# Final transpose-and-store phase recut from eight 512-token halves into sixteen 256-token quarters, with output DMAs issued from the ScalarE queue

A Trainium2 kernel in raw Bass, reviewed for correctness before it was run.

## The reference

~~~python
import numpy as np
import jax
import jax.numpy as jnp
def _softmax(x, axis=-1):
    return jax.nn.softmax(x, axis=axis)
def _gelu(x):
    return jax.nn.gelu(x, approximate=True)
def _silu(x):
    return jax.nn.silu(x)
def _sigmoid(x):
    return jax.nn.sigmoid(x)
def _layernorm(x, axis=-1, eps=1e-05):
    m = jnp.mean(x, axis=axis, keepdims=True)
    v = jnp.var(x, axis=axis, keepdims=True)
    return (x - m) / jnp.sqrt(v + eps)
def _scatter_add(tgt, idx, src, axis=0):
    return tgt.at[idx].add(src)
def _segment_sum(src, seg, n):
    return jax.ops.segment_sum(src, seg, n)
kernel_name = 'mk_conv_attn_hybrid_d2_conv_nchw512_r2_e1adaa'
def setup_inputs(seed: int=0):
    np.random.seed(seed)
    _w = jnp.asarray
    def _rec_inputs():
        import jax
        import jax.numpy as jnp
        _gk = jax.random.key(seed)
        x = 7.22e-05 + 1 * jax.random.normal(jax.random.fold_in(_gk, 1), (4, 256, 32, 32), jnp.float32)
        return x
    x = _rec_inputs()
    def _L0_conv_setup():
        import jax, jax.numpy as jnp
        import numpy as np
        B, C, H, W = (4, 256, 32, 32)
        IC = C // 2
        EPS = 1e-05
        def _conv1x1(x, w, b=None):
            y = jnp.einsum('bchw,oc->bohw', x, w)
            if b is not None:
                y = y + b[None, :, None, None]
            return y
        key = jax.random.key(seed)
        ks = jax.random.split(key, 20)
        rn = lambda i, sh, s=0.02: jax.random.normal(ks[i], sh, jnp.float32) * s
        return {'xA': jax.random.normal(ks[0], (B, C, H, W), jnp.float32), 'wk': rn(1, (IC, C)), 'bk': rn(2, (IC,)), 'wv': rn(3, (IC, C)), 'bv': rn(4, (IC,)), 'wq': rn(5, (IC, C)), 'bq': rn(6, (IC,)), 'wwg': rn(7, (IC, IC)), 'bn1_g': jnp.ones((IC,), jnp.float32), 'bn1_b': rn(8, (IC,)), 'bn1_m': rn(9, (IC,)), 'bn1_v': jax.random.uniform(ks[10], (IC,), jnp.float32, 0.5, 1.5), 'wout': rn(11, (C, IC)), 'bout': rn(12, (C,)), 'bn2_g': jnp.ones((C,), jnp.float32), 'bn2_b': rn(13, (C,)), 'bn2_m': rn(14, (C,)), 'bn2_v': jax.random.uniform(ks[15], (C,), jnp.float32, 0.5, 1.5)}
    _L0_conv_all = _L0_conv_setup()
    _L0_conv_in = {k: v for k, v in _L0_conv_all.items() if k in ('wk', 'bk', 'wv', 'bv', 'wq', 'bq', 'wwg', 'bn1_g', 'bn1_b', 'bn1_m', 'bn1_v', 'wout', 'bout', 'bn2_g', 'bn2_b', 'bn2_m', 'bn2_v')}
    del _L0_conv_all
    def _L1_attn_setup():
        import jax, jax.numpy as jnp
        import numpy as np
        DIM = 256
        HEADS = 8
        B, N = (4, 1024)
        key = jax.random.key(seed)
        k1, k2, k3 = jax.random.split(key, 3)
        x = jax.random.normal(k1, (B, N, DIM), dtype=jnp.float32)
        w_qkv = jax.random.normal(k2, (DIM, 3 * DIM), dtype=jnp.float32) * DIM ** (-0.5)
        w_out = jax.random.normal(k3, (DIM, DIM), dtype=jnp.float32) * DIM ** (-0.5)
        b_out = jnp.zeros((DIM,), dtype=jnp.float32)
        return {'x': x, 'w_qkv': w_qkv, 'w_out': w_out, 'b_out': b_out}
    _L1_attn_all = _L1_attn_setup()
    _L1_attn_in = {k: v for k, v in _L1_attn_all.items() if k in ('w_qkv', 'w_out', 'b_out')}
    del _L1_attn_all
    def _L1_ffn_setup():
        import jax, jax.numpy as jnp
        import numpy as np
        NUM_EXPERTS = 8
        TOP_K = 2
        key = jax.random.key(seed)
        ks = jax.random.split(key, 6)
        d, h, E = (256, 1024, NUM_EXPERTS)
        s = 0.02
        return {'x': jax.random.normal(ks[0], (4, 2048, d), dtype=jnp.float32), 'Wr': jax.random.normal(ks[1], (d, E), dtype=jnp.float32) * s, 'W1': jax.random.normal(ks[2], (E, d, h), dtype=jnp.float32) * s, 'b1': jax.random.normal(ks[3], (E, h), dtype=jnp.float32) * s, 'W2': jax.random.normal(ks[4], (E, h, d), dtype=jnp.float32) * s, 'b2': jax.random.normal(ks[5], (E, d), dtype=jnp.float32) * s}
    _L1_ffn_all = _L1_ffn_setup()
    _L1_ffn_in = {k: v for k, v in _L1_ffn_all.items() if k in ('Wr', 'W1', 'b1', 'W2', 'b2')}
    del _L1_ffn_all
    return {'x': x, 'L0_conv_wk': _L0_conv_in['wk'], 'L0_conv_bk': _L0_conv_in['bk'], 'L0_conv_wv': _L0_conv_in['wv'], 'L0_conv_bv': _L0_conv_in['bv'], 'L0_conv_wq': _L0_conv_in['wq'], 'L0_conv_bq': _L0_conv_in['bq'], 'L0_conv_wwg': _L0_conv_in['wwg'], 'L0_conv_bn1_g': _L0_conv_in['bn1_g'], 'L0_conv_bn1_b': _L0_conv_in['bn1_b'], 'L0_conv_bn1_m': _L0_conv_in['bn1_m'], 'L0_conv_bn1_v': _L0_conv_in['bn1_v'], 'L0_conv_wout': _L0_conv_in['wout'], 'L0_conv_bout': _L0_conv_in['bout'], 'L0_conv_bn2_g': _L0_conv_in['bn2_g'], 'L0_conv_bn2_b': _L0_conv_in['bn2_b'], 'L0_conv_bn2_m': _L0_conv_in['bn2_m'], 'L0_conv_bn2_v': _L0_conv_in['bn2_v'], 'L1_attn_w_qkv': _L1_attn_in['w_qkv'], 'L1_attn_w_out': _L1_attn_in['w_out'], 'L1_attn_b_out': _L1_attn_in['b_out'], 'L1_ffn_Wr': _L1_ffn_in['Wr'], 'L1_ffn_W1': _L1_ffn_in['W1'], 'L1_ffn_b1': _L1_ffn_in['b1'], 'L1_ffn_W2': _L1_ffn_in['W2'], 'L1_ffn_b2': _L1_ffn_in['b2']}
def reference(x, L0_conv_wk, L0_conv_bk, L0_conv_wv, L0_conv_bv, L0_conv_wq, L0_conv_bq, L0_conv_wwg, L0_conv_bn1_g, L0_conv_bn1_b, L0_conv_bn1_m, L0_conv_bn1_v, L0_conv_wout, L0_conv_bout, L0_conv_bn2_g, L0_conv_bn2_b, L0_conv_bn2_m, L0_conv_bn2_v, L1_attn_w_qkv, L1_attn_w_out, L1_attn_b_out, L1_ffn_Wr, L1_ffn_W1, L1_ffn_b1, L1_ffn_W2, L1_ffn_b2):
    import jax
    import jax.numpy as jnp
    def _L0_conv_ref(xA, wk, bk, wv, bv, wq, bq, wwg, bn1_g, bn1_b, bn1_m, bn1_v, wout, bout, bn2_g, bn2_b, bn2_m, bn2_v):
        import jax, jax.numpy as jnp
        import numpy as np
        B, C, H, W = (4, 256, 32, 32)
        IC = C // 2
        EPS = 1e-05
        def _conv1x1(x, w, b=None):
            y = jnp.einsum('bchw,oc->bohw', x, w)
            if b is not None:
                y = y + b[None, :, None, None]
            return y
        b, c, h, w = xA.shape
        n = h * w
        k = _conv1x1(xA, wk, bk).reshape(b, IC, n)
        v = _conv1x1(xA, wv, bv).reshape(b, IC, n)
        q = _conv1x1(xA, wq, bq).reshape(b, IC, n)
        attn = jax.nn.softmax(jnp.einsum('bcn,bcm->bnm', v, q), axis=2)
        av = jnp.einsum('bcn,bnm->bcm', k, attn)
        avw = jnp.einsum('oc,bcn->bon', wwg, av)
        scale1 = bn1_g / jnp.sqrt(bn1_v + EPS)
        avw = (avw - bn1_m[None, :, None]) * scale1[None, :, None] + bn1_b[None, :, None]
        avw = avw.reshape(b, IC, h, w)
        o = _conv1x1(avw, wout, bout)
        scale2 = bn2_g / jnp.sqrt(bn2_v + EPS)
        o = (o - bn2_m[None, :, None, None]) * scale2[None, :, None, None] + bn2_b[None, :, None, None]
        return jax.nn.relu(o + xA)
    def _L1_attn_ref(x, w_qkv, w_out, b_out):
        import jax, jax.numpy as jnp
        import numpy as np
        DIM = 256
        HEADS = 8
        B, N = (4, 1024)
        b, n, dim = x.shape
        h = HEADS
        d = dim // h
        scale = dim ** (-0.5)
        qkv = x @ w_qkv
        qkv = qkv.reshape(b, n, 3, h, d).transpose(2, 0, 3, 1, 4)
        q, k, v = (qkv[0], qkv[1], qkv[2])
        dots = jnp.einsum('bhid,bhjd->bhij', q, k) * scale
        attn = jax.nn.softmax(dots, axis=-1)
        out = jnp.einsum('bhij,bhjd->bhid', attn, v)
        out = out.transpose(0, 2, 1, 3).reshape(b, n, dim)
        return out @ w_out + b_out
    def _L1_ffn_ref(x, Wr, W1, b1, W2, b2):
        import jax, jax.numpy as jnp
        import numpy as np
        NUM_EXPERTS = 8
        TOP_K = 2
        B, S, D = x.shape
        E = Wr.shape[1]
        flat = x.reshape(B * S, D)
        logits = flat @ Wr
        top_vals, top_idx = jax.lax.top_k(logits, TOP_K)
        top_w = jax.nn.softmax(top_vals, axis=-1)
        N = flat.shape[0]
        gates = jnp.zeros((N, E), dtype=flat.dtype).at[jnp.arange(N)[:, None], top_idx].add(top_w)
        out = jnp.zeros_like(flat)
        for e in range(E):
            hdn = jax.nn.gelu(flat @ W1[e] + b1[e], approximate=False)
            y = hdn @ W2[e] + b2[e]
            out = out + gates[:, e:e + 1] * y
        return out.reshape(B, S, D)
    def _gn(v, G=32, eps=1e-05):
        B_, C_, H_, W_ = v.shape
        g = v.reshape(B_, G, C_ // G, H_, W_)
        m = jnp.mean(g, axis=(2, 3, 4), keepdims=True)
        s = jnp.var(g, axis=(2, 3, 4), keepdims=True)
        return ((g - m) / jnp.sqrt(s + eps)).reshape(v.shape)
    def _ln_c(v, eps=1e-06):
        m = jnp.mean(v, axis=1, keepdims=True)
        s = jnp.var(v, axis=1, keepdims=True)
        return (v - m) / jnp.sqrt(s + eps)
    def _ln_t(v, eps=1e-05):
        m = jnp.mean(v, axis=-1, keepdims=True)
        s = jnp.var(v, axis=-1, keepdims=True)
        return (v - m) / jnp.sqrt(s + eps)
    def _to_tokens(v):
        B_, C_, H_, W_ = v.shape
        return v.reshape(B_, C_, H_ * W_).transpose(0, 2, 1)
    def _from_tokens(t, like):
        B_, C_, H_, W_ = like.shape
        return t.transpose(0, 2, 1).reshape(B_, C_, H_, W_)
    x = _L0_conv_ref(x, L0_conv_wk, L0_conv_bk, L0_conv_wv, L0_conv_bv, L0_conv_wq, L0_conv_bq, L0_conv_wwg, L0_conv_bn1_g, L0_conv_bn1_b, L0_conv_bn1_m, L0_conv_bn1_v, L0_conv_wout, L0_conv_bout, L0_conv_bn2_g, L0_conv_bn2_b, L0_conv_bn2_m, L0_conv_bn2_v)
    t = _to_tokens(x)
    t = t + _L1_attn_ref(_ln_t(t), L1_attn_w_qkv, L1_attn_w_out, L1_attn_b_out)
    t = t + _L1_ffn_ref(_ln_t(t), L1_ffn_Wr, L1_ffn_W1, L1_ffn_b1, L1_ffn_W2, L1_ffn_b2)
    x = _from_tokens(t, x)
    return x
_drawn_inputs = setup_inputs
def setup_inputs(seed=0):
    import zlib
    import numpy as np
    out = dict(_drawn_inputs(seed))
    spreads = {'L0_conv_bn1_g': (1.0, 0.6), 'L0_conv_bn2_g': (1.0, 0.6), 'L1_attn_b_out': (0.0, 0.1)}
    factors = {'L0_conv_wk': 8.0,
     'L0_conv_bk': 8.0,
     'L0_conv_wv': 8.0,
     'L0_conv_bv': 8.0,
     'L0_conv_wq': 8.0,
     'L0_conv_bq': 64.0,
     'L0_conv_wwg': 8.0,
     'L0_conv_bn1_b': 4.557,
     'L0_conv_bn1_m': 3.99,
     'L0_conv_bn1_v': 8.0,
     'L0_conv_wout': 4.014,
     'L0_conv_bn2_v': 5.229,
     'L1_ffn_b1': 7.943,
     'L1_ffn_b2': 2.81,
     'L0_conv_bout': 5.237,
     'L0_conv_bn2_b': 3.449,
     'L0_conv_bn2_m': 4.976}
    for name, (base, spread) in spreads.items():
        noise = np.random.default_rng([zlib.crc32(name.encode()), seed]).standard_normal(out[name].shape)
        drawn = base * np.exp(spread * noise) if base else spread * noise
        out[name] = jnp.asarray(drawn.astype(out[name].dtype))
    for name, factor in factors.items():
        out[name] = (out[name] * factor).astype(out[name].dtype)
    return out
~~~

## The kernel before

This version passed the check below.

Parts that the change does not touch are left out, as marked.

~~~python
from contextlib import ExitStack
import concourse.bass as bass
from concourse import mybir
F32 = mybir.dt.float32
F16 = mybir.dt.float16
I32 = mybir.dt.int32
ALU = mybir.AluOpType
ACT = mybir.ActivationFunctionType
X_AXIS = mybir.AxisListType.X
P = 128
B, C, N = 4, 256, 1024
CC = C // P
NT = N // P
HALF = 512
IC = 128
HEADS, D = 8, 32
GH = 4
GROUPS = HEADS // GH
QK_ROWS = 3 * D
E, HID = 8, 1024
HC = HID // P
TT = 256
PAIRS, SINGLES = 31, 9
assert (PAIRS - 1) % 6 == 0 and 2 * PAIRS + SINGLES >= (2 * B * N) // P + E - 1 and SINGLES > E and PAIRS % 2
TILES = PAIRS + SINGLES
WHOLE = B * 8 - 2
EARLY_MAX = (2 * (B - 1) * N - E * (TT - 1)) // TT
REGION = B * N + TT
TABLE = TILES
LOADS = 7
VECTORS = 13
WSCALE = 64.0
MSCALE = 64.0
WE = 8192
BIG = 3.0e38
EPS = 1e-5
LOAD_GROUP = 16 * 7
LOAD_MAX = 16 * 2
QN = 256
UNITS = GROUPS * N // QN
STEPS = 4 * UNITS
LEAD = 7
LAG = 2
LATE = 3
DUMP = 2304
LISTS = 6
EARLY = 8
PROJECT_AT, STATS_AT = (2, 3, 4, 6, 7, 8, 10, 11), (3, 4, 5, 7, 8, 9, 11, 12)
VAR_AT, SD_AT, RSTD_AT = 13, 14, 15
NORM_AT, HIGH_AT = (16, 17, 19, 20, 22, 23, 25, 26), (18, 21, 24, 27)
PICK_AT, RANK_AT, PLACE_AT = (13, 14, 15, 16, 17), 18, (18, 19, 20)
GEXP_AT, GATE_AT = 18, 20
SCATTER_AT = tuple(range(21, 29))
LAST_PIECES = (0, 4, 7, 10, 13, 16)
COUNT_AT, EARLY_AT = 21, (21, 22, 23, 24, 25, 26, 27)
assert EARLY == E and EARLY <= EARLY_MAX
DIRECT = tuple(range(13, 29))
BATCH_SLOTS = UNITS + NT + 1
FIRST_SLOTS = 1 + UNITS
ROW = 2 * C
WIDE = C + E
FREE = 1
PLACES = ("tk_made st_res1 pv_made fT_made st_v st_res0 rT_kept_v "
          "hs_kept st_out0 st_out1 st_out2 st_out3 f_kept qhi_kept qlo_kept vt_kept_a vt_kept_v idx_kept "
          "nrm_kept sum_kept y_kept f_out st_q0 st_q1 y_made y_out late_on")
def max_groups(t, first, last):
    if first and t < 4:
        return [4 + 2 * t + n for n in range(1 if t == 3 else 2)]
    return [] if last and t + LEAD >= STEPS else [t + LEAD]
def group_place(n):
    unit, i, k = n // 4, n // 2 % 2, n % 2
    return unit // 4 % 2, unit % 4 * QN + i * P, k
def direct(n):
    return n // STEPS > 0 and n % STEPS in DIRECT
def pairs_through(n):
    return sum(not direct(m) for m in range(n + 1))
def rows_loaded(t):
    wide = sum(m < PAIRS for m in range(t % 2, t + 1, 2))
    return 32 * wide + 16 * ((t // 2 + 1) - wide)
def row_unit(t, first, last):
    if first and t < 4:
        return 1 if t == 2 else None
    return t // 4 + 1 if t % 4 == 1 and not (last and t // 4 + 1 == UNITS) else None
def hybrid_block(nc, x, wk, bk, wv, bv, wq, bq, wwg, bn1_g, bn1_b, bn1_m, bn1_v, wout, bout,
                 bn2_g, bn2_b, bn2_m, bn2_v, w_qkv, w_out, b_out, wr, w1, b1, w2, b2, out):
    ctx = ExitStack()
    def sem(name):
        return ctx.enter_context(nc.semaphore(name))
    def scratch(name, shape, dt):
        return nc.dram_tensor(name, shape, dt, kind="Internal").ap()
    q_hi_d, q_lo_d = scratch("q_hi_d", (B * C, N), F16), scratch("q_lo_d", (B * C, N), F16)
    k_hi_d, k_lo_d = scratch("k_hi_d", (B * C, N), F16), scratch("k_lo_d", (B * C, N), F16)
    v_d = scratch("v_d", (B * N, C), F32)
    res0_d = scratch("res0_d", (B * N, C), F32)
    res1_d = scratch("res1_d", (B * N + DUMP, C), F32)
    list_d = scratch("list_d", (E * REGION + TT, 3), I32)
    rows_d = scratch("rows_d", (B * N, ROW), F16)
    inv_d = scratch("inv_d", (2, GH, QN), F32)
    late_d = scratch("late_d", (P, LATE * WE), F16)
    with ctx:
        def sb(name, shape, dt):
            return ctx.enter_context(nc.sbuf_tensor(name, shape, dt))
        WB = sb("WB", [P, E, WE], F16)
        WORK = sb("WORK", [P, 17664], F32)
        PP = [ctx.enter_context(nc.psum_tensor(f"PP{i}", [P, 2 * HALF], F32)) for i in range(4)]
# ... lines 106 to 149 left out
        QV = take(2048)
        qc, vc = [QV[:, i * N:(i + 1) * N].bitcast(F16).rearrange("p (s n) -> p s n", s=2) for i in range(2)]
        kT = take(1024)
        PA = take(3072)
        prob = [PA[:, i * N:(i + 1) * N] for i in range(3)]
        SPARE = WB[:, E - LATE - 1].bitcast(F32)
        prob.append(SPARE[:, 2 * N:3 * N])
        planes = "p (c n) -> p c n"
        XB = [X0, SPARE[:, 0:2 * N].rearrange(planes, c=CC), X0,
# ... lines 159 to 163 left out
        VT = tok
        QS = take(2048)
# ... lines 166 to 186 left out
        QP = take(4096).bitcast(F16).rearrange("p (u h n) -> p u h n", u=2, h=GH)
        VV = [take(1024).rearrange("p (j d) -> p j d", j=NT)]
        KP = [None, take(2048).bitcast(F16).rearrange(stacked, h=GH)]
        OS = take(2048).rearrange("p (g n) -> p g n", g=GROUPS)
# ... lines 191 to 194 left out
        TABLE_AT = o[0] - CC * WIDE
        rows = word_view(17664 - NT * ROW // 2, NT * ROW // 2).bitcast(F16)\
            .rearrange("p (t s c) -> p t s c", t=NT, s=2)
        LATEW = WB[:, E - LATE:E, :].rearrange("p e n -> p (e n)")
        PR = [word[:, at:at + 8 * QN].rearrange("p (j h n) -> p j h n", j=2, h=GH) for word, at in
              ((WB[:, E - 3].bitcast(F32), 0), (WB[:, E - 3].bitcast(F32), 8 * QN), (WB[:, E - 2].bitcast(F32), 0))]
        PS = [WB[:, E - 2].bitcast(F32)[:, at:at + 4 * QN].rearrange("p (h n) -> p h n", h=GH)
              for at in (8 * QN, 12 * QN)]
        QM = WB[:, E - 1, 0:2 * N].rearrange("p (u n) -> p u n", u=2)
        KM = WB[:, E - 1, 2 * N:4 * N].rearrange("p (u n) -> p u n", u=2)
        AV = WB[:, E - 1, 4 * N:4 * N + 8 * QN].bitcast(F32).rearrange("p (u n) -> p u n", u=2)
# ... lines 206 to 208 left out
        XS = [take(ROW) for _ in range(2)]
# ... lines 210 to 214 left out
        TB = take(1024)
        b2b = take(2048).rearrange("p (e c) -> p e c", e=E)
        take(2048)
        hs.append(take(2048).bitcast(F16).rearrange(split_f16, s=2, k=HC))
        ysb = [take(512).rearrange("p (a c) -> p a c", a=2) for _ in range(2)]
        assert o[0] <= TABLE_AT
        o[0] = TABLE_AT + CC * WIDE
        TC = take(752)
        MAIN = PAIRS - EARLY
        cmp = TB[:, 0:MAIN * E].rearrange("p (s e) -> p s e", s=MAIN)
        over = TB[:, 248:504].rearrange("p (w k e) -> p w k e", w=2, e=E)
        cnt, lists, incl = TC[:, 0:8], TC[:, 8:16], TC[:, 16:24]
        thr = TC[:, 32:48]
        seq, seqc = TC[:, 48:88], TC[:, 88:128]
        te, tk = TC[:, 128:168], TC[:, 168:208]
        one8, step8, two4 = TC[:, 208:216], TC[:, 216:224], TC[:, 224:228]
        near9, far9, less9, more9 = [TC[:, 228 + 72 * i:300 + 72 * i].rearrange("p (s e) -> p s e", s=SINGLES)
                                     for i in range(4)]
        two9 = TC[:, 516:552].rearrange("p (s e) -> p s e", s=SINGLES)
        tile_need = TC[:, 516:524].bitcast(I32)
        tile_e, tile_row = TC[:, 552:552 + TABLE].bitcast(I32), TC[:, 592:592 + TABLE].bitcast(I32)
        q9, far_q, twos, side, near_e, near_row, far_e, far_row, is_near = [
            TC[:, 632 + SINGLES * i:632 + SINGLES * (i + 1)] for i in range(9)]
        ups, odd, incl1, cut = [TC[:, 713 + E * i:713 + E * (i + 1)] for i in range(4)]
        last_odd = TC[:, 745:746]
        spare, to_spare = TB[:, 504:504 + TABLE], TB[:, 544:544 + TABLE]
        seq8 = TC[:, 24:32]
        over8, cmp8, full8 = [TC[:, 228 + 72 * i:292 + 72 * i].rearrange("p (s e) -> p s e", e=E) for i in range(3)]
        cnt3, full, excl, in_cap, ex_cap, e8, prev8, k8, e8_row = [TC[:, 444 + E * i:452 + E * i] for i in range(9)]
        PHASE_C = o[0]
        o[0] = 0
        tf = [take(1024).rearrange("p (t c) -> p t c", t=4) for _ in range(2 * B)]
        ob = [take(1024).rearrange("p (c n) -> p c n", c=CC) for _ in range(4)]
        assert 17664 - NT * ROW // 2 >= PHASE_C
        SCORES = [PP[0][:, 0:HALF], PP[0][:, HALF:2 * HALF], PP[1][:, 0:HALF]]
        WEIGHED = PP[1][:, HALF:2 * HALF]
        TURNED = ((PP[1], (6, 7)), (PP[3], (3, 4, 5)), (PP[2], (0, 1, 2)))
        def turned_tokens(g):
            bank, of = TURNED[g]
            return bank[:, :].rearrange("p (c n) -> p c n", c=CC)[:, :, 0:len(of) * (P + E)]\
                .rearrange("p c (t n) -> p t c n", t=len(of)), slice(of[0], of[-1] + 1)
        def slots_before(b, first):
            return FIRST_SLOTS - UNITS if first else b * BATCH_SLOTS + (FIRST_SLOTS - BATCH_SLOTS)
        FINAL_SLOTS = FIRST_SLOTS + (B - 1) * BATCH_SLOTS
        def slot_bank(before, k):
            odd = before % 2 if isinstance(before, int) else FIRST_SLOTS % 2
            return PP[2][:, (odd + k) % 2 * HALF:((odd + k) % 2 + 1) * HALF]
        def hidden_bank(k):
            return PP[k // 2 % 2][:, (k % 2) * HALF:(k % 2) * HALF + TT]
        def turned_bank(u):
            return PP[3][:, u * HALF:(u + 1) * HALF].bitcast(F16)
        S = {}
        def s(name):
            if name not in S:
                S[name] = sem(name)
            return S[name]
        for name in ("ld_qv ld_vec wqv_kept q_low v_low ld_w ld_x0 ld_x1 ld_y0 ld_y1 bst_kept pool_const pe_prep dve_prep act_prep "
                     "q_made v_made k_made q_kept v_kept k_kept sc_made max_kept exp_kept ks_kept "
                     "av_made y1_kept cv_made cv_kept x1_kept tk_made tk_kept_a stat_kept "
                     "sd_kept ln_kept lnT_made lnT_kept_a lnT_kept_v qk_made qhi_kept qlo_kept vt_made "
                     "vt_kept_a vt_kept_v res0_kept st_res0 st_v st_q0 st_q1 "
                     "ld_stage0 ld_stage1 split_hi split_lo st_last "
# ... lines 277 to 281 left out
                     "y_made y_kept st_y0 st_y1 y_out tile_on f_kept "
                     "fT_made f_out st_out0 st_out1 st_out2 st_out3 kone_kept scatter_on t1_free gather_on lb_made wrc_kept wT_made wT_kept wp_made wp_kept "
                     "early_kept gate_kept ld_p0 ld_p1 ld_p2 late_on nrm_last cnt_kept ld_f0 ld_f1 ld_f2 ld_f3 ld_f4 ld_f5 ld_f6 ld_f7 st_rows ld_l0 ld_l1 ld_l2 ld_l3 ld_l4 ld_l5 ones_kept").split():
            s(name)
# ... lines 286 to 288 left out
        BA = 30
        @block.sync
        def _(sp):
# ... lines 292 to 376 left out
            def store_res1(tail, n):
                sp.wait_ge(s("stat1_kept"), n)
                sp.dma_start(res1_d[bass.ds(tail * N, N), :].rearrange("(t p) c -> p t c", p=P), t1)\
                  .then_inc(s("st_res1"), 16)
            def store_rows(tail, n):
# ... lines 382 to 443 left out
            def load_list(t):
# ... lines 445 to 448 left out
                sp.dma_start(lb[:, t % LISTS, 0:2 if wide else 1],
                             list_d[bass.ds(r, TT if wide else P), :].rearrange("(a p) n -> p a n", p=P))\
                  .then_inc(s(f"ld_l{t % LISTS}"), 16)
            sp.wait_ge(s("early_kept"), 1)
            sp.wait_ge(s("st_list"), 16 * 2 * NT * (B - 1))
            for t in range(LISTS):
                load_list(t)
            store_res1(B - 1, B)
            sp.wait_ge(s("ld_p0"), 16)
            sp.sem_inc(s("late_on"), 1)
            sp.dma_start(b2b, b2.rearrange("(o e) c -> o e c", o=1).broadcast_to((P, E, C)))\
              .then_inc(s("ld_b2"), 16)
            for k in (1, 2):
                sp.wait_ge(s(f"ld_p{k}"), 16)
                sp.sem_inc(s("late_on"), 1)
            for t in range(LISTS, EARLY):
                load_list(t)
            store_rows(B - 1, B)
            sp.wait_ge(s("st_res1"), FREE + 16 * B)
            sp.wait_ge(s("st_rows"), 16 * B)
            sp.wait_ge(s("ld_nm"), 32 * UNITS * B)
            sp.wait_ge(s("st_list"), 16 * 2 * NT * B)
            sp.wait_ge(s("table_kept"), 1)
            for t in range(EARLY, PAIRS):
                load_list(t)
            sp.wait_ge(s("singles_kept"), 1)
            for t in range(PAIRS, TILES):
                load_list(t)
            ov = out.rearrange("b (c p) h w -> b p c (h w)", p=P)
            sp.wait_ge(s("y_out"), FREE + TILES)
            for h in range(2 * B):
                sp.dma_start(tf[h], res1_d[h * HALF:(h + 1) * HALF, :].rearrange("(t p) c -> p t c", p=P))\
                  .then_inc(s(f"ld_f{h}"), 16)
            for h in range(2 * B):
                sp.wait_ge(s("f_out"), FREE + h + 1)
                sp.dma_start(ov[h // 2, :, :, (h % 2) * HALF:(h % 2 + 1) * HALF], ob[h % 4])\
                  .then_inc(s(f"st_out{h % 4}"), 16)
            for u in range(4):
                sp.wait_ge(s(f"st_out{u}"), FREE + 16 * (2 * B // 4))
        @block.gpsimd
        def _(pool):
            def one_where(m, op, base):
                pool.affine_select(out=m[:, :], in_=m[:, :], compare_op=op, fill=1.0, base=base,
                                   pattern=[[-1, P]], channel_multiplier=1)
            for m in (identf, ident16, below16):
                pool.memset(m[:, :], 0.0)
            pool.memset(ones16[:, :], 1.0)
            pool.memset(onesf[:, :], 1.0)
            pool.drain()
            one_where(identf, ALU.not_equal, 0)
            one_where(ident16, ALU.not_equal, 0)
            one_where(below16, ALU.is_ge, 0)
            for e in range(E):
                pool.memset(w8[:, e:e + 1], float(E - e))
                pool.memset(ebase[:, e:e + 1], float(REGION * e))
            pool.iota(meta[:, :, :, 0], pattern=[[P, B * NT], [0, 2]], base=0, channel_multiplier=1)
            pool.iota(meta[:, :, :, 1], pattern=[[P, B * NT], [0, 2]], base=0, channel_multiplier=1)
            pool.drain()
            pool.sem_inc(s("pool_const"), 1)
            parts = []
            for e in list(range(E - LATE, E)) + list(range(E - LATE)):
                for c in range(CC):
                    parts.append((e, w1[e].rearrange("(c p) n -> p c n", p=P)[:, c, :], c * HID, CC * HID))
                for c in range(2):
                    src = w2[e].rearrange("(k p) n -> p k n", p=P)[:, c * 4:c * 4 + 4, :]
                    parts.append((e, src, 2 * CC * HID + c * HID, HC * C))
            def load_part(i):
                dst = stage[:, i % 2, :]
# ... lines 517 to 522 left out
            pool.iota(fill[:, :, 0], pattern=[[0, per]], base=0, channel_multiplier=0)
            pool.iota(fill[:, :, 1], pattern=[[1, per]], base=B * N, channel_multiplier=per - TT)
            pool.memset(fill[:, :, 2], 0)
            pool.drain()
            pool.dma_start(list_d[0:E * REGION, :].rearrange("(p j) n -> p j n", p=P), fill).then_inc(s("st_zero"), 16)
            pool.dma_start(list_d[E * REGION:, :].rearrange("(o j) n -> o j n", o=1), fill[0:1, 0:TT])\
                .then_inc(s("st_zero"), 16)
            for i, (e, _, at, gap) in enumerate(parts):
# ... lines 531 to 544 left out
            pool.drain()
            for k in range(B * N // TT):
                pool.memset(thr[:, k:k + 1], float(TT * k))
            pool.iota(seq.bitcast(I32), pattern=[[1, TABLE]], base=0, channel_multiplier=0)
            for k in range(4):
# ... lines 550 to 605 left out
            def store_output(t):
# ... lines 607 to 609 left out
                for a in range(2 if wide else 1):
                    pool.indirect_dma_start(
                        res1_d[:, :], bass.IndirectOffsetOnAxis(ap=lb[:, t % LISTS, a, 1:2], axis=0),
                        ysb[u][:, a], None, compute_op=ALU.add).then_inc(s(f"st_y{u}"), 16)
            def output_landed(t):
# ... lines 615 to 635 left out
        def _(act):
# ... lines 637 to 652 left out
            def split_weights(b, i):
# ... lines 654 to 657 left out
                hi = WB[:, bass.ds(e, 1), at:at + HID].rearrange("p o n -> p (o n)")
                act.activation(hi, w, ACT.Copy, scale=WSCALE)
                act.activation(w, w, ACT.Copy, scale=WSCALE).then_inc(s("split_hi"), 1)
            def tokens(b, last):
                for i in range(NT):
# ... lines 663 to 675 left out
                for g in (1, 0, 2):
# ... lines 677 to 679 left out
                    else:
                        act.wait_ge(s("bst_kept"), b * 2 + (1 if g == 0 else 2))
                    act.activation(tok[:, of].rearrange("p t (c n) -> p t c n", c=CC), made[:, :, :, 0:P], ACT.Copy)
                    act.activation(lgp[:, :, of].rearrange("p c t e -> p t c e"), made[:, :, :, P:P + E], ACT.Copy)\
                       .then_inc(s("tk_kept_a"), 1)
                act.wait_ge(s("stat_kept"), b + 1)
# ... lines 686 to 690 left out
                for c in range(CC):
                    act.wait_ge(s("lnT_made"), b * 2 + (c + 1))
                    act.activation(lnT[:, c, 0], PP[c][:, :], ACT.Copy).then_inc(s("lnT_kept_a"), 1)
                for u in range(4):
                    act.wait_ge(s("qk_made"), b * 4 + (u + 1))
                    if u >= 2:
                        act.wait_ge(s(f"st_q{u % 2}"), FREE + b * 64 + 32)
                    act.activation(qs[:, u % 2, 0], PP[(u + 2) % 4][:, :], ACT.Copy,
                                   scale=(C ** -0.5 if u < 2 else 1.0) / WSCALE).then_inc(s("qhi_kept"), 1)
                    if u < 2:
                        split_weights(b, 6 + u)
                act.wait_ge(s("vt_made"), b * 2 + 1)
                act.wait_ge(s("st_res0"), FREE + b * 16 + 16)
                act.activation(VT[:, 0:4], PP[2][:, :].rearrange("p (t c) -> p t c", t=4), ACT.Copy,
                               scale=1.0 / WSCALE)\
                   .then_inc(s("vt_kept_a"), 1)
# ... lines 707 to 722 left out
            def tail_high(part, n, src):
                act.wait_ge(s("ln1_kept"), 4 * (n - 1) + part + 1)
                if part == 0 and n > 1:
                    act.wait_ge(s("st_rows"), 16 * (n - 1))
                act.activation(rows[:, 2 * part:2 * part + 2, 0, :], src, ACT.Copy).then_inc(s("hi_kept"), 1)
            def keep_sums(n):
                if n >= 2:
                    act.wait_ge(s("nrm_kept"), FREE + n - 1)
                act.wait_ge(s("pv_made"), FREE + 4 * n + 4)
                act.activation(AV[:, n % 2], WEIGHED, ACT.Copy).then_inc(s("sum_kept"), 1)
            def tail_gate(n):
                act.wait_ge(s("pick_kept"), n)
# ... lines 735 to 768 left out
            tail_deviations(B)
            tail_gate(B)
            def norm_pair(part):
                for t in (2 * part, 2 * part + 1):
                    op = act.activation(t1[:, t], t1[:, t], ACT.Identity,
                                        bias=small[:, 4, t:t + 1], scale=small[:, 3, t:t + 1])
                op.then_inc(s("ln1_kept"), 1)
                tail_high(part, B, t1[:, 2 * part:2 * part + 2])
            def gelus(t):
                width = TT if t < PAIRS else P
                e = act.value_load(tile_e[0:1, t:t + 1], min_val=0, max_val=E - 1)
                for k in range(HC):
                    if t and k % 2 == 0:
                        act.wait_ge(s("hs_kept"), FREE + 4 * (t - 1) + k // 2 + 1)
                    act.wait_ge(s("h_made"), t * HC + (k + 1))
                    act.activation(hid[:, k, 0:width], hidden_bank(k)[:, 0:width], ACT.Gelu,
                                   bias=b1c[:, bass.ds(e, 1), k], scale=1.0 / WSCALE)\
                       .then_inc(s("h_kept"), 1)
            act.wait_ge(s("early_kept"), 1)
            for t in range(TILES):
                if t == EARLY:
                    act.wait_ge(s("table_kept"), 1)
                if t == PAIRS:
                    act.wait_ge(s("singles_kept"), 1)
                gelus(t)
                if t == 0:
                    act.wait_ge(s("st_res1"), FREE + 16 * B)
                if t < NT // 2:
                    norm_pair(t)
            for h in range(2 * B):
                u = h % 4
                act.wait_ge(s("fT_made"), FREE + h + 1)
                act.wait_ge(s(f"st_out{u}"), FREE + 16 * (h // 4))
                act.activation(ob[u], PP[u][:, :].rearrange("p (c n) -> p c n", c=CC), ACT.Copy)\
                   .then_inc(s("f_out"), 1)
        @block.tensor
        def _(pe):
            def product(dst, pairs, sem_name=None):
                for n, (lhsT, rhs) in enumerate(pairs):
                    mm = pe.matmul(dst, lhsT, rhs, start=(n == 0), stop=(n == len(pairs) - 1))
                if sem_name:
                    mm.then_inc(s(sem_name), 1)
            pe.wait_ge(s("pool_const"), 1)
            pe.wait_ge(s("ld_qv"), 32)
            for i, raw in enumerate((wq_raw, wv_raw)):
                for c in range(CC):
                    mm = pe.transpose(PP[3 - i][:, 2 * i * C + c * P:2 * i * C + (c + 1) * P],
                                      raw[:, c * P:(c + 1) * P], identf[:, :])
                mm.then_inc(s("pe_prep"), 1)
            def project_half(n, dst, w, c):
                for h in range(2):
                    here = slice(h * HALF, (h + 1) * HALF)
                    mm = pe.matmul(dst[:, here], w[:, c], XB[n][:, c, here], start=(c == 0), stop=(c == CC - 1))
                return mm
            def project_q(n, c):
                if c == 0 or not n:
                    pe.wait_ge(s(f"ld_{'xy'[n % 2]}{c}"), n // 2 * 16 + 16)
                if n and not c:
                    pe.wait_ge(s("cv_kept"), 2 * n - 1)
                    pe.wait_ge(s(f"ld_{'xy'[n % 2]}1"), n // 2 * 16 + 16)
                mm = project_half(n, PP[0], wqT, c)
                if c == CC - 1:
                    mm.then_inc(s("q_made"), 1)
            def project_v(n):
# ... lines 833 to 844 left out
            def tokens(b, last):
                def scores(i):
# ... lines 847 to 856 left out
                    for h in range(2):
                        product(PP[i % 3][:, h * HALF:(h + 1) * HALF],
                                [(vc[:, sv, i * P:(i + 1) * P], qc[:, sq, h * HALF:(h + 1) * HALF])
                                 for sv, sq in ((0, 0), (0, 1), (1, 0))],
                                "sc_made" if h else None)
                def weigh(i):
# ... lines 863 to 866 left out
                    for h in range(2):
                        mm = pe.matmul(PP[3][:, h * HALF:(h + 1) * HALF], kTs[i % 4],
                                       prob[i % 4][:, h * HALF:(h + 1) * HALF],
                                       start=(i == 0), stop=(i == NT - 1))
                    mm.then_inc(s("av_made"), 1)
# ... lines 872 to 877 left out
                for c in range(CC):
                    for h in range(2):
                        pe.wait_ge(s("y1_kept"), b * 2 + (h + 1))
                        product(PP[c][:, h * HALF:(h + 1) * HALF], [(woT[:, c], y1[:, h * HALF:(h + 1) * HALF])],
                                "cv_made" if h else None)
                if not last:
# ... lines 884 to 909 left out
                for u in range(4):
                    for w, d in ((0, 0), (1, 0), (0, 1)):
                        if u == 0 and d:
                            pe.wait_ge(s("lnT_kept_v"), b * 2 + 2)
                        for c in range(CC):
                            for h in range(2):
                                here = slice(h * HALF, (h + 1) * HALF)
                                mm = pe.matmul(PP[(u + 2) % 4][:, here], wqkv16[:, w, c, u * P:(u + 1) * P],
                                               lnT[:, c, d, here], start=(w + d + c == 0),
# ... lines 919 to 959 left out
            def max_group(n, b, before):
# ... lines 961 to 967 left out
                for h in range(GH):
                    rows_at = slice(h * D, (h + 1) * D)
                    mm = pe.matmul(PP[2 + h // 2][:, h % 2 * HALF:(h % 2 + 1) * HALF], QM[rows_at, g, at:at + P],
                                   KM[rows_at, g, k * HALF:(k + 1) * HALF], start=True, stop=True)
                mm.then_inc(s("mx_made"), 1)
                group[0] = n
# ... lines 974 to 1078 left out
            for i in range(CC):
                product(PP[1][:, HALF + i * E:HALF + (i + 1) * E], [(woTf[:, c, i], wrc[:, c]) for c in range(CC)],
                        "wp_made" if i == CC - 1 else None)
            pe.wait_ge(s("wp_kept"), 1)
# ... lines 1083 to 1095 left out
            def turn(t, u, n_load, wide=True):
# ... lines 1097 to 1099 left out
                for q in range(4):
                    for a in range(2 if wide else 1):
                        at = q * TT + a * P
                        mm = pe.transpose(turned_bank(u)[:, at:at + P],
                                          xs[u][:, a, q // 2, (q % 2) * P:(q % 2 + 1) * P], ident16[:, :])
                mm.then_inc(s("xT_made"), 1)
            MEET = ((0, 0), (0, 1), (1, 0))
            def first(t, u, e, wide=True):
                width = TT if wide else P
                pe.wait_ge(s("xT_kept"), t + 1)
                if t < 2:
# ... lines 1111 to 1121 left out
            def second(t, u, e, wide=True, after=None):
# ... lines 1123 to 1125 left out
                for a in halves:
                    pairs = [(hs[u][:, d, k, a * P:(a + 1) * P], weights(e, 2 * CC * HID + (w * HC + k) * C, C))
                             for w, d in MEET for k in range(HC)]
                    for n, (lhsT, rhs) in enumerate(pairs):
                        mm = pe.matmul(PP[2][:, u * HALF + a * C:u * HALF + (a + 1) * C], lhsT, rhs,
                                       start=(n == 0), stop=(n == len(pairs) - 1))
                        if after is not None and a == 0 and n == 15:
                            later = expert(slice(after, after + 1))
                mm.then_inc(s("y_made"), 1)
                return later
            turn(0, 0, rows_loaded(0))
            pe.wait_ge(s("early_kept"), 1)
            e_past, e_now = None, expert(slice(0, 1))
            for t in range(TILES + 1):
                if t == EARLY - 1:
                    pe.wait_ge(s("table_kept"), 1)
                if t == PAIRS - 2:
                    pe.wait_ge(s("singles_kept"), 1)
                if t < TILES:
                    first(t, t % 2, e_now, t < PAIRS)
                if t + 1 < TILES:
                    turn(t + 1, (t + 1) % 2, rows_loaded(t + 1), t + 1 < PAIRS)
                if t == 1:
                    pe.wait_ge(s("idx_kept"), FREE + B)
                    product(PP[2][:, HALF:HALF + E], [(ones16[:, :], held16[:, :])], "cnt_made")
                e_next = None
                if t:
                    if t > 2:
                        pe.wait_ge(s("y_kept"), FREE + t - 2)
                    elif t == 2:
                        pe.wait_ge(s("cnt_kept"), 1)
                    e_next = second(t - 1, (t - 1) % 2, e_past, t - 1 < PAIRS, t + 1 if t + 1 < TILES else None)
                elif t + 1 < TILES:
                    e_next = expert(slice(1, 2))
                e_past, e_now = e_now, e_next
            for h in range(2 * B):
                u = h % 4
                pe.wait_ge(s(f"ld_f{h}"), 16)
                if h >= 4:
                    pe.wait_ge(s("f_out"), FREE + h - 3)
                for c in range(CC):
                    for t in range(4):
                        mm = pe.transpose(PP[u][:, c * HALF + t * P:c * HALF + (t + 1) * P],
                                          tf[h][:, t, c * P:(c + 1) * P], identf[:, :])
                mm.then_inc(s("fT_made"), 1)
        @block.vector
        def _(dve):
            def per_tile(a):
                return a.unsqueeze(2).broadcast_to((P, a.shape[1], E))
            def per_expert(a, n):
                return a.unsqueeze(1).broadcast_to((P, n, E))
            dve.memset(ones_all, 1.0).then_inc(s("ones_kept"), 1)
            dve.memset(held16[:, :], 0.0)
            for i, dst in enumerate((wqT, wvT)):
                dve.wait_ge(s("pe_prep"), i + 1)
                dve.tensor_copy(dst, PP[3 - i][:, 2 * i * C:(2 * i + 1) * C].rearrange("p (c n) -> p c n", c=CC))\
                   .then_inc(s("wqv_kept"), 1)
            dve.wait_ge(s("ld_vec"), 16 * VECTORS)
            dve.tensor_scalar(bkr, identf[:, :], 0.0, vec[:, BK:BK + 1], ALU.mult, ALU.add)
            dve.tensor_scalar(vec[:, 24:25], vec[:, V1:V1 + 1], EPS, None, ALU.add)
            dve.tensor_scalar(vec[:, 25:27], vec[:, V2:V2 + 2], EPS, None, ALU.add)
            dve.drain()
            dve.sem_inc(s("dve_prep"), 1)
            dve.wait_ge(s("pe_prep"), 3)
            dve.tensor_copy(woT, PP[2][:, 0:256].rearrange("p (c n) -> p c n", c=CC))
            dve.tensor_copy(wwgT, PP[2][:, 256:384])
            dve.tensor_copy(b1c[:, :, :], PP[2][:, 384:384 + E * HC].rearrange("p (e k) -> p e k", e=E))
            dve.drain()
            dve.sem_inc(s("dve_prep"), 1)
            dve.wait_ge(s("act_prep"), 1)
            dve.reciprocal(vec[:, 27:30], vec[:, 24:27])
            dve.drain()
# ... lines 1198 to 1247 left out
            def tokens(b, last):
# ... lines 1249 to 1264 left out
                for h in range(2):
                    n = slice(h * HALF, (h + 1) * HALF)
                    dve.tensor_scalar(y1[:, n], PP[3][:, n], vec[:, S1:S1 + 1], vec[:, BE1:BE1 + 1],
                                      ALU.mult, ALU.add).then_inc(s("y1_kept"), 1)
# ... lines 1269 to 1419 left out
            def early_table(part, before):
# ... lines 1421 to 1448 left out
                else:
                    dve.scalar_tensor_tensor(out=k8, in0=k8, scalar=float(TT), in1=e8_row, op0=ALU.mult, op1=ALU.add)
                    dve.drain()
                    dve.tensor_copy(tile_row[:, 0:EARLY], k8)
# ... lines 1453 to 1508 left out
            dve.wait_ge(s("wT_made"), 1)
            dve.tensor_copy(woTf, PP[1][:, 0:HALF].rearrange("p (c i n) -> p c i n", c=CC, i=CC))\
               .then_inc(s("wT_kept"), 1)
            dve.wait_ge(s("wp_made"), 1)
            dve.tensor_copy(wo_sb[:, :, C:WIDE], PP[1][:, HALF:HALF + CC * E].rearrange("p (c e) -> p c e", c=CC))\
               .then_inc(s("wp_kept"), 1)
            for b in range(B):
# ... lines 1516 to 1520 left out
            def keep_turned(t, u, wide=True):
                width = TT if wide else P
                dve.wait_ge(s("xT_made"), t + 1)
                dve.tensor_copy(xT[u][:, :, 0:width], turned_bank(u).rearrange("p (s n) -> p s n", s=4)[:, :, 0:width])\
                   .then_inc(s("xT_kept"), 1)
            def split_hidden(t, u, wide=True):
                width = TT if wide else P
                for j in range(HC // 2):
                    dve.wait_ge(s("h_kept"), t * HC + (2 * j + 2))
# ... lines 1530 to 1536 left out
            def keep_output(t, u, e, slot, wide=True):
# ... lines 1538 to 1540 left out
                dve.scalar_tensor_tensor(
                    out=ysb[u][:, 0:n], in0=PP[2][:, u * HALF:u * HALF + n * C].rearrange("p (a c) -> p a c", a=n),
                    scalar=1.0 / WSCALE, in1=b2b[:, bass.ds(e, 1), :].broadcast_to((P, n, C)),
                    op0=ALU.mult, op1=ALU.add)
# ... lines 1545 to 1550 left out
            def count_lists():
                dve.scalar_tensor_tensor(out=cnt, in0=u8[:, :], scalar=float(-TT), in1=cnt3,
                                         op0=ALU.mult, op1=ALU.add)
                dve.tensor_copy(seqc, seq.bitcast(I32))
# ... lines 1555 to 1557 left out
                for w, least in enumerate((cnt, cut)):
                    dve.tensor_tensor(over[:, w], per_expert(least, B * N // TT), per_tile(thr), ALU.is_gt)
                dve.drain()
                dve.tensor_reduce(ups, over[:, 0].rearrange("p k e -> p e k"), X_AXIS, ALU.add)
# ... lines 1562 to 1580 left out
            def place_pairs():
# ... lines 1582 to 1588 left out
                dve.drain()
                dve.tensor_scalar(te[:, 0:MAIN], te[:, 0:MAIN], float(TT), None, ALU.mult)
                dve.drain()
                dve.scalar_tensor_tensor(out=te[:, 0:MAIN], in0=tk[:, 0:MAIN], scalar=float(REGION), in1=te[:, 0:MAIN],
# ... lines 1593 to 1628 left out
            def singles_far():
# ... lines 1630 to 1633 left out
                dve.drain()
                dve.tensor_scalar(near_row, near_row, float(TT), None, ALU.mult)
                dve.tensor_tensor(far9, per_expert(incl, SINGLES), per_tile(far_row), ALU.is_le)
                dve.drain()
# ... lines 1638 to 1647 left out
                dve.drain()
                dve.scalar_tensor_tensor(out=far_row, in0=far_row, scalar=float(TT), in1=side, op0=ALU.mult, op1=ALU.add)
                dve.drain()
                dve.scalar_tensor_tensor(out=far_row, in0=far_e, scalar=float(REGION), in1=far_row,
# ... lines 1652 to 1693 left out
            for t in range(TILES):
# ... lines 1695 to 1702 left out
                if t == 0:
                    dve.wait_ge(s("cnt_made"), 1)
                    dve.tensor_copy(cnt3, PP[2][:, HALF:HALF + E]).then_inc(s("cnt_kept"), 1)
                    dve.wait_ge(s("ld_b2"), 16)
                keep_output(t, t % 2, e, t, t < PAIRS)
# ... lines 1708 to 1715 left out
_INS = ["x", "L0_conv_wk", "L0_conv_bk", "L0_conv_wv", "L0_conv_bv", "L0_conv_wq", "L0_conv_bq",
# ... lines 1717 to 1720 left out
_OUTS = [((4, 256, 32, 32), "float32")]
def kernel(**inputs):
# ... lines 1723 to 1728 left out
    for name in _INS:
        a = _np.ascontiguousarray(inputs[name])
        arrays[f"in_{name}_dram"] = a
        args.append(nc.dram_tensor(f"in_{name}_dram", a.shape, _mybir.dt.from_np(a.dtype), kind="ExternalInput").ap())
    for i, (shape, dtype) in enumerate(_OUTS):
        dt = _mybir.dt.from_np(_np.dtype(dtype))
        args.append(nc.dram_tensor(f"out_{i}_dram", shape, dt, kind="ExternalOutput").ap())
# ... lines 1736 to 1739 left out
~~~

## The change

The closing phase reads token rows from `res1_d`, transposes them on TensorE, copies PSUM to SBUF on ScalarE and stores the channel-major output. The change halves the piece size so that loads, transposes, copies and stores pipeline more finely. Each piece fills exactly one PSUM bank, all eight banks rotate, and eight output buffers replace four. ScalarE issues each store itself right after its copy, which leaves the sync queue to the loads.

~~~diff
--- before.py
+++ after.py
@@ -58,8 +58,9 @@
 BATCH_SLOTS = UNITS + NT + 1
 FIRST_SLOTS = 1 + UNITS
 ROW = 2 * C
 WIDE = C + E
+QUARTERS = B * N // TT
 FREE = 1
 PLACES = ("tk_made st_res1 pv_made fT_made st_v st_res0 rT_kept_v "
           "hs_kept st_out0 st_out1 st_out2 st_out3 f_kept qhi_kept qlo_kept vt_kept_a vt_kept_v idx_kept "
           "nrm_kept sum_kept y_kept f_out st_q0 st_q1 y_made y_out late_on")
@@ -242,10 +243,10 @@
         over8, cmp8, full8 = [TC[:, 228 + 72 * i:292 + 72 * i].rearrange("p (s e) -> p s e", e=E) for i in range(3)]
         cnt3, full, excl, in_cap, ex_cap, e8, prev8, k8, e8_row = [TC[:, 444 + E * i:452 + E * i] for i in range(9)]
         PHASE_C = o[0]
         o[0] = 0
-        tf = [take(1024).rearrange("p (t c) -> p t c", t=4) for _ in range(2 * B)]
-        ob = [take(1024).rearrange("p (c n) -> p c n", c=CC) for _ in range(4)]
+        tf = [take(HALF).rearrange("p (t c) -> p t c", t=2) for _ in range(QUARTERS)]
+        ob = [take(HALF).rearrange("p (c n) -> p c n", c=CC) for _ in range(8)]
         assert 17664 - NT * ROW // 2 >= PHASE_C
         SCORES = [PP[0][:, 0:HALF], PP[0][:, HALF:2 * HALF], PP[1][:, 0:HALF]]
         WEIGHED = PP[1][:, HALF:2 * HALF]
         TURNED = ((PP[1], (6, 7)), (PP[3], (3, 4, 5)), (PP[2], (0, 1, 2)))
@@ -475,17 +476,13 @@
             for t in range(PAIRS, TILES):
                 load_list(t)
             ov = out.rearrange("b (c p) h w -> b p c (h w)", p=P)
             sp.wait_ge(s("y_out"), FREE + TILES)
-            for h in range(2 * B):
-                sp.dma_start(tf[h], res1_d[h * HALF:(h + 1) * HALF, :].rearrange("(t p) c -> p t c", p=P))\
-                  .then_inc(s(f"ld_f{h}"), 16)
-            for h in range(2 * B):
-                sp.wait_ge(s("f_out"), FREE + h + 1)
-                sp.dma_start(ov[h // 2, :, :, (h % 2) * HALF:(h % 2 + 1) * HALF], ob[h % 4])\
-                  .then_inc(s(f"st_out{h % 4}"), 16)
-            for u in range(4):
-                sp.wait_ge(s(f"st_out{u}"), FREE + 16 * (2 * B // 4))
+            for h in range(QUARTERS):
+                if h >= 8:
+                    sp.wait_ge(s(f"ld_f{h % 8}"), 16)
+                sp.dma_start(tf[h], res1_d[h * TT:(h + 1) * TT, :].rearrange("(t p) c -> p t c", p=P))\
+                  .then_inc(s(f"ld_f{h % 8}"), 16)
         @block.gpsimd
         def _(pool):
             def one_where(m, op, base):
                 pool.affine_select(out=m[:, :], in_=m[:, :], compare_op=op, fill=1.0, base=base,
@@ -794,14 +791,20 @@
                 if t == 0:
                     act.wait_ge(s("st_res1"), FREE + 16 * B)
                 if t < NT // 2:
                     norm_pair(t)
-            for h in range(2 * B):
-                u = h % 4
+            ov = out.rearrange("b (c p) h w -> b p c (h w)", p=P)
+            for h in range(QUARTERS):
                 act.wait_ge(s("fT_made"), FREE + h + 1)
-                act.wait_ge(s(f"st_out{u}"), FREE + 16 * (h // 4))
-                act.activation(ob[u], PP[u][:, :].rearrange("p (c n) -> p c n", c=CC), ACT.Copy)\
-                   .then_inc(s("f_out"), 1)
+                if h >= 8:
+                    act.wait_ge(s(f"st_out{h % 4}"), FREE + 16 * (h // 4 - 1))
+                act.activation(ob[h % 8], PP[h // 2 % 4][:, h % 2 * HALF:(h % 2 + 1) * HALF].rearrange("p (c n) -> p c n", c=CC),
+                               ACT.Copy).then_inc(s("f_out"), 1)
+                act.wait_ge(s("f_out"), FREE + h + 1)
+                act.dma_start(ov[h // 4, :, :, (h % 4) * TT:(h % 4 + 1) * TT], ob[h % 8])\
+                   .then_inc(s(f"st_out{h % 4}"), 16)
+            for u in range(4):
+                act.wait_ge(s(f"st_out{u}"), FREE + 16 * (QUARTERS // 4))
         @block.tensor
         def _(pe):
             def product(dst, pairs, sem_name=None):
                 for n, (lhsT, rhs) in enumerate(pairs):
@@ -1157,16 +1160,16 @@
                     e_next = second(t - 1, (t - 1) % 2, e_past, t - 1 < PAIRS, t + 1 if t + 1 < TILES else None)
                 elif t + 1 < TILES:
                     e_next = expert(slice(1, 2))
                 e_past, e_now = e_now, e_next
-            for h in range(2 * B):
-                u = h % 4
-                pe.wait_ge(s(f"ld_f{h}"), 16)
-                if h >= 4:
-                    pe.wait_ge(s("f_out"), FREE + h - 3)
+            for h in range(QUARTERS):
+                at = h % 2 * HALF
+                pe.wait_ge(s(f"ld_f{h % 8}"), 16 * (h // 8 + 1))
+                if h >= 8:
+                    pe.wait_ge(s("f_out"), FREE + h - 7)
                 for c in range(CC):
-                    for t in range(4):
-                        mm = pe.transpose(PP[u][:, c * HALF + t * P:c * HALF + (t + 1) * P],
+                    for t in range(2):
+                        mm = pe.transpose(PP[h // 2 % 4][:, at + c * TT + t * P:at + c * TT + (t + 1) * P],
                                           tf[h][:, t, c * P:(c + 1) * P], identf[:, :])
                 mm.then_inc(s("fT_made"), 1)
         @block.vector
         def _(dve):
~~~

## The check

The check is the build for the chip, then a run in the instruction-level simulator with its race detector on. The run must end, and the outputs must be finite and agree with the reference within bounds. The ways it can end:

A. it passes
B. a data race: two accesses to the same memory (SBUF, PSUM or DRAM) that nothing orders, a PSUM bank conflict among them
C. a semaphore race: a wait that different increments can meet, or an increment or clear that is not ordered with a wait and can change what the wait sees
D. deadlock or hang: instructions wait on each other for ever, whether the build finds the cycle, the simulator stops, or the run times out
E. NaN or inf turns up in an output or on the way
F. wrong values: finite, but they differ from the reference by more than the check allows
G. a read of memory that was never written or still holds another tile's data, or an access out of bounds
H. the build refuses the kernel: no space, an operand or instruction that the hardware rules do not allow, or a check of the builder such as low-precision accumulation
I. the chip stops the program with an error

## The review, before the run

**Layout.** `tf` is 16 × 512 words and `ob` is 8 × 512, so the phase still covers words 0 to 12287 of `WORK`, as before. `tf[h]` is [P, 2, 256] and matches `res1_d[h * TT:(h + 1) * TT]` regrouped. `ob` is [P, 2, 256] and matches `ov[h // 4, :, :, (h % 4) * TT:...]`. Four quarters make one batch of 1024 tokens. Safe.

**Reuse of earlier memory.** The first load still follows `sp.wait_ge(s("y_out"), FREE + TILES)`. The first transposes follow the loads, and the first `ob` writes follow `fT_made`. This is the order that covered the same words and banks before.

**PSUM.** Piece h uses bank h % 8. Columns `at + c * TT + t * P` span 512 fp32, one bank. PE reuses a bank at h ≥ 8 after `f_out >= FREE + h - 7`, the copy of piece h − 8. ACT reads a piece only after `fT_made >= FREE + h + 1`. PE and ACT are never in the same bank together. Safe.

**Load semaphores.** `ld_f{h % 8}` now carries two DMAs. SP waits for 16 before issuing the second, so the increments are ordered. PE's waits at 16 and 32 each have one meaning. Safe.

**Copy to store.** `act.wait_ge(s("f_out"), FREE + h + 1)` stands between the activation and the DMA that reads `ob`. Safe.

**Progress and totals.** PE needs SP's load of its piece and, for h ≥ 8, `f_out` of eight pieces earlier, and in its load loop SP needs only its own earlier loads. Each `st_out` receives four DMAs, 64 in all, and the final wait is `FREE + 16 * (QUARTERS // 4)` = FREE + 64. No cycle.

**Store semaphores: the place deserving least trust.** There are eight `ob` buffers but only four `st_out` semaphores. Reuse is guarded by

`act.wait_ge(s(f"st_out{h % 4}"), FREE + 16 * (h // 4 - 1))`, for h ≥ 8 only.

For `st_out0`:
- h = 0 issues a store of `ob[0]`, +16.
- h = 4 issues a store of `ob[4]`, +16. No wait on `st_out0` comes before it, so both stores can be in flight.
- h = 8 waits for FREE + 16, meaning "store 0 has finished reading `ob[0]`", and then overwrites `ob[0]`.

That threshold can be met by store 0, by store 4, or by a mix of their per-engine increments. Nothing in ACT's stream orders the two completions: `fT_made` and `f_out` concern only transposes and copies. Sharing the ACT queue is no substitute. The Trainium skill's DMA page says completion is not FIFO per issuing engine, and that two in-flight DMAs sharing a semaphore can pass an intermediate threshold early.

The pattern persists. At h = 12 the wait is FREE + 32; stores 0, 4 and 8 have been issued, and any two could supply it. The same holds for `st_out1` to `st_out3`.

The old code was sound. With four buffers and four semaphores, ACT waited for FREE + 16·(h // 4), everything issued so far on that semaphore, before it made the copy that released the next store. Each semaphore had one DMA in flight. The new SP load loop keeps that property with its extra wait; the store loop does not.

The likely report is an ambiguous semaphore wait. The same hole could instead appear as ACT writing `ob[0]` while store 0 reads it. If the detector treated DMAs of one queue as completing in order, the version would pass, since the rest checks out.

A repair would use eight store semaphores, one per buffer. Another would wait for `FREE + 16 * (h // 4)` before each store with h ≥ 4.

**Numerics.** The phase does fp32 transposes against `identf` and plain copies, unchanged.

A 0.09, B 0.09, C 0.77, D 0.01, E 0.005, F 0.01, G 0.01, H 0.01, I 0.005

Forecast: C

## The result

The version failed with a semaphore race.

~~~text
SemaphoreRace: Activation (I-7550) waits for semaphore $212 st_out0 >= 17, which can be met by Activation (I-7519) (incremented it to 17) and also by Activation (I-7535) (incremented it to 33): on hardware the wait may pass after either.
~~~

## The repair

A later version passed the same check. Against the failing version:

~~~diff
--- before.py
+++ after.py
@@ -55,20 +55,20 @@
 COUNT_AT, EARLY_AT = 21, (21, 22, 23, 24, 25, 26, 27)
 assert EARLY == E and EARLY <= EARLY_MAX
 DIRECT = tuple(range(13, 29))
 BATCH_SLOTS = UNITS + NT + 1
 FIRST_SLOTS = 1 + UNITS
 ROW = 2 * C
 WIDE = C + E
 QUARTERS = B * N // TT
 FREE = 1
-PLACES = ("tk_made st_res1 pv_made fT_made st_v st_res0 rT_kept_v "
-          "hs_kept st_out0 st_out1 st_out2 st_out3 f_kept qhi_kept qlo_kept vt_kept_a vt_kept_v idx_kept "
+PLACES = ("tk_made st_res1 pv_made fT_made st_v st_res0 "
+          "hs_kept qhi_kept qlo_kept vt_kept_a vt_kept_v idx_kept "
           "nrm_kept sum_kept y_kept f_out st_q0 st_q1 y_made y_out late_on")
 def max_groups(t, first, last):
     if first and t < 4:
         return [4 + 2 * t + n for n in range(1 if t == 3 else 2)]
     return [] if last and t + LEAD >= STEPS else [t + LEAD]
 def group_place(n):
     unit, i, k = n // 4, n // 2 % 2, n % 2
     return unit // 4 % 2, unit % 4 * QN + i * P, k
 def direct(n):
@@ -271,23 +271,23 @@
             return S[name]
         for name in ("ld_qv ld_vec wqv_kept q_low v_low ld_w ld_x0 ld_x1 ld_y0 ld_y1 bst_kept pool_const pe_prep dve_prep act_prep "
                      "q_made v_made k_made q_kept v_kept k_kept sc_made max_kept exp_kept ks_kept "
                      "av_made y1_kept cv_made cv_kept x1_kept tk_made tk_kept_a stat_kept "
                      "sd_kept ln_kept lnT_made lnT_kept_a lnT_kept_v qk_made qhi_kept qlo_kept vt_made "
                      "vt_kept_a vt_kept_v res0_kept st_res0 st_v st_q0 st_q1 "
                      "ld_stage0 ld_stage1 split_hi split_lo st_last "
                      "ld_g0 ld_g1 ld_m0 ld_m1 sum_kept rstd_kept ld_nm mx_made mx_kept pair_kept ld_sum inv_kept st_inv ld_inv0 ld_inv1 st_made e_kept pv_made nrm_kept "
                      "c_made c_kept nm_kept nmr_kept ld_wo ld_res0 stat1_kept "
-                     "sd1_kept ln1_kept hi_kept rows_kept rT_kept_v pick_kept "
+                     "sd1_kept ln1_kept hi_kept rows_kept pick_kept "
                      "gexp_kept idx_kept st_list st_res1 cnt_made table_kept zero_kept "
                      "ld_b2 singles_kept st_zero ld_xs0 ld_xs1 xT_made xT_kept h_made h_kept hs_kept "
-                     "y_made y_kept st_y0 st_y1 y_out tile_on f_kept "
-                     "fT_made f_out st_out0 st_out1 st_out2 st_out3 kone_kept scatter_on t1_free gather_on lb_made wrc_kept wT_made wT_kept wp_made wp_kept "
+                     "y_made y_kept st_y0 st_y1 y_out tile_on "
+                     "fT_made f_out st_out0 st_out1 st_out2 st_out3 st_out4 st_out5 st_out6 st_out7 kone_kept scatter_on t1_free gather_on lb_made wrc_kept wT_made wT_kept wp_made wp_kept "
                      "early_kept gate_kept ld_p0 ld_p1 ld_p2 late_on nrm_last cnt_kept ld_f0 ld_f1 ld_f2 ld_f3 ld_f4 ld_f5 ld_f6 ld_f7 st_rows ld_l0 ld_l1 ld_l2 ld_l3 ld_l4 ld_l5 ones_kept").split():
             s(name)
         block = ctx.enter_context(nc.Block())
         BQ, BV, BK, G1, BB1, M1, V1, S1, BE1 = range(9)
         BO, G2, BB2, M2, V2, S2, BE2 = (10 + 2 * i for i in range(7))
         BA = 30
         @block.sync
         def _(sp):
             xv = x.rearrange("b (c p) h w -> b p c (h w)", p=P)
@@ -790,26 +790,26 @@
                 gelus(t)
                 if t == 0:
                     act.wait_ge(s("st_res1"), FREE + 16 * B)
                 if t < NT // 2:
                     norm_pair(t)
             ov = out.rearrange("b (c p) h w -> b p c (h w)", p=P)
             for h in range(QUARTERS):
                 act.wait_ge(s("fT_made"), FREE + h + 1)
                 if h >= 8:
-                    act.wait_ge(s(f"st_out{h % 4}"), FREE + 16 * (h // 4 - 1))
+                    act.wait_ge(s(f"st_out{h % 8}"), 16)
                 act.activation(ob[h % 8], PP[h // 2 % 4][:, h % 2 * HALF:(h % 2 + 1) * HALF].rearrange("p (c n) -> p c n", c=CC),
                                ACT.Copy).then_inc(s("f_out"), 1)
                 act.wait_ge(s("f_out"), FREE + h + 1)
                 act.dma_start(ov[h // 4, :, :, (h % 4) * TT:(h % 4 + 1) * TT], ob[h % 8])\
-                   .then_inc(s(f"st_out{h % 4}"), 16)
-            for u in range(4):
-                act.wait_ge(s(f"st_out{u}"), FREE + 16 * (QUARTERS // 4))
+                   .then_inc(s(f"st_out{h % 8}"), 16)
+            for u in range(8):
+                act.wait_ge(s(f"st_out{u}"), 16 * (QUARTERS // 8))
         @block.tensor
         def _(pe):
             def product(dst, pairs, sem_name=None):
                 for n, (lhsT, rhs) in enumerate(pairs):
                     mm = pe.matmul(dst, lhsT, rhs, start=(n == 0), stop=(n == len(pairs) - 1))
                 if sem_name:
                     mm.then_inc(s(sem_name), 1)
             pe.wait_ge(s("pool_const"), 1)
             pe.wait_ge(s("ld_qv"), 32)
~~~

## Which parts matter

Each of these was run through the same check:

- only the part of the repair at lines 64 to 65 (from `PLACES = ("tk_made st_res1 pv_made fT_made st_v st_res0 rT_kept_v "`) of the failing version: failed with a semaphore race ("SemaphoreRace: Activation (I-7544) waits for semaphore $212 st_out0 >= 17, which can be met part-way through Activation (I-7513) (incremented it to 16), Activation (I-7529) (incremented it to 32): on hardware the wait may pass before all of it has landed.")
- only the part of the repair at lines 280 to 284 (from `"sd1_kept ln1_kept hi_kept rows_kept rT_kept_v pick_kept "`) of the failing version: failed with a semaphore race, as before
- only the part of the repair at lines 799 to 799 (from `act.wait_ge(s(f"st_out{h % 4}"), FREE + 16 * (h // 4 - 1))`) of the failing version: failed with a semaphore race, as before
- only the part of the repair at lines 804 to 806 (from `.then_inc(s(f"st_out{h % 4}"), 16)`) of the failing version: passed the check

## Why

**The fault.** Output buffers rotate by eight (`ob[h % 8]`), but their stores count on four semaphores. Two lines clash: `.then_inc(s(f"st_out{h % 4}"), 16)` on the store, and `act.wait_ge(s(f"st_out{h % 4}"), FREE + 16 * (h // 4 - 1))` before a buffer is used again. The wait starts only at `h >= 8`.

**The arithmetic.**
- The tool prints 17 and 33 for the first two stores, so `st_out0` starts at `FREE` = 1.
- Among the trips with h % 4 = 0, the threshold is 17 only at h = 8: 1 + 16 · (2 − 1).
- Before h = 8, ScalarE has issued store 0 (to 17) and store 4 (to 33) on `st_out0`. No wait on `st_out0` stands between them.
- The wait at h = 8 is meant to say that store 0 has finished with `ob[0]`. Store 4, or a mix of both stores' increments, reaches 17 as well. The printed message names stores 0 and 4 as the two that can meet the wait.

The same pairing holds for `st_out1` to `st_out3`. At h = 12 the threshold is 33 with stores 0, 4 and 8 issued. The tool printed only the first case.

**What removes it.** The run of lines 804 to 806 alone passed. They give each buffer its own semaphore, `s(f"st_out{h % 8}")`, and make the final waits cover eight. Then only store 0 has counted on `st_out0` when h = 8 waits for 17. Store 8 is issued after that wait.

In that partial version line 799 is still the old one. At h = 12 it waits for `st_out0` >= 33, which is store 8, while it guards `ob[4]`, whose store counts on `st_out4`. The check accepted this. The code gives no direct wait for store 4 before `ob[4]` is rewritten. What order remains comes from both stores having the same shape and going through one queue. The run does not show which rule the detector applied.

The end of that version still counts out. The waits for 33 at h = 12 to 15 already complete `st_out0` to `st_out3`. `st_out4` to `st_out7`, which are not in `PLACES`, reach 32 from two stores each.

**The other parts.**
- Line 799 in its new form, `act.wait_ge(s(f"st_out{h % 8}"), 16)`, names the store of the very buffer to be overwritten. Alone it failed. In that version stores 0 and 4 still share `st_out0`, and with `st_out0` still starting at 1 the threshold 16 is one short of the 17 that store 0 reaches. It also asks at h = 12 for `st_out4`, which nothing in that version increments. Beside lines 804 to 806 and the `PLACES` edit it makes the guard direct; without the `PLACES` edit the wait for 16 on `st_out0` to `st_out3` could pass after 15 of a store's 16 increments.
- The `PLACES` edit makes `st_out0` to `st_out3` start at 0, to suit thresholds without `FREE`. Alone it failed: the steps became 16 and 32, and the old threshold 17 fell part-way through.
- Lines 280 to 284 list the new names and drop `rT_kept_v` and `f_kept`. Alone they failed as before. `s()` creates a missing semaphore on first use, and the passing part relied on that.

The whole repair cures the fault. Each `st_out` carries two stores, and the second is issued only after the wait for the first.

**Not settled.** The message of the line 799 run is not printed. Whether line 799 and the `PLACES` edit are needed for more than a direct guard is not shown.

## On a chip

Yes, it could do harm: the sixteen increments that carry `st_out0` from 1 to 17 could be a mix from stores 0 and 4, so ScalarE could overwrite `ob[0]` while a slow DMA engine still reads it for store 0, leaving wrong values in the output with no error. This rests on the Trainium skill's page "DMA: Bandwidth & Descriptors", which says the engines of one DMA finish independently and that two DMAs in flight on one semaphore can pass an intermediate wait early; no chip run is shown.

## The review in hindsight

The review was right, and the first trip it worked out is the one the tool named. The deciding step was to set "eight `ob` buffers but only four `st_out` semaphores" side by side and count `st_out0` trip by trip: store 0, store 4, then a wait for 17 at h = 8 with both possibly in flight. It also refused to accept the shared ACT queue as an order, and contrasted the load loop, where `sp.wait_ge(s(f"ld_f{h % 8}"), 16)` keeps one DMA per semaphore in flight.

Its first proposed repair, eight store semaphores with one per buffer, is what the later version does. Its second, a wait for `FREE + 16 * (h // 4)` before each store with h ≥ 4, is not run. No real flaw shows in the argument.

## What to carry to other kernels

When a change deepens a buffer rotation, check that the completion semaphores rotate with it: list, for each semaphore, every DMA issued before each wait on it. Where several of those DMAs can be in flight together, a threshold below the sum of their increments can be met by the wrong DMA, or by parts of several. Either give each buffer in flight its own semaphore, and check that the wait before reuse names that buffer's semaphore at the value its store completes, or wait for everything issued on a semaphore before issuing the next DMA that counts on it, as the load loop here does. When a semaphore's starting value changes, change every threshold on it too: the `PLACES` edit alone moved the wait into the middle of a DMA's increment.
